# A change to a kernel

A Trainium2 kernel in raw Bass. Each change is traced through the code before it is run; then its result is given, and at the end why.

## The inputs

From the reference program:

~~~python
kernel_name = 'mk_adaln_d1_jaxref_r8_0cb672'
_drawn_inputs = setup_inputs
def setup_inputs(seed: int=0):
    np.random.seed(seed)
    _w = jnp.asarray
    def _L0_attn_setup():
        import jax, jax.numpy as jnp
        import numpy as np
        HEADS = 8
        BLOCK = 32
        key = jax.random.key(seed)
        ks = jax.random.split(key, 4)
        b, n, d, f = (4, 512, 128, 128)
        x = jax.random.normal(ks[0], (b, n, d), dtype=jnp.float32)
        w_qkv = jax.random.normal(ks[1], (3 * d, d), dtype=jnp.float32) * d ** (-0.5)
        w_out = jax.random.normal(ks[2], (d, d), dtype=jnp.float32) * d ** (-0.5)
        b_out = jnp.zeros((d,), dtype=jnp.float32)
        proj = jax.random.normal(ks[3], (HEADS, d // HEADS, f), dtype=jnp.float32) * (d // HEADS) ** (-0.5)
        return {'x': x, 'w_qkv': w_qkv, 'w_out': w_out, 'b_out': b_out, 'proj': proj}
    _L0_attn_in = _L0_attn_setup()
    def _L0_ffn_setup():
        import jax, jax.numpy as jnp
        import numpy as np
        E, D, F, GATE_DIM = (8, 128, 512, 16)
        B, T = (2, 256)
        key = jax.random.key(seed)
        ks = jax.random.split(key, 7)
        s = 0.02
        return {'hidden_states': jax.random.normal(ks[0], (B, T, D), dtype=jnp.float32), 'w_red': jax.random.normal(ks[1], (D, GATE_DIM), dtype=jnp.float32) * s, 'wg': jax.random.normal(ks[2], (E, GATE_DIM), dtype=jnp.float32), 'w1': jax.random.normal(ks[3], (E, D, F), dtype=jnp.float32) * s, 'b1': jax.random.normal(ks[4], (E, F), dtype=jnp.float32) * s, 'w2': jax.random.normal(ks[5], (E, F, D), dtype=jnp.float32) * s, 'b2': jax.random.normal(ks[6], (E, D), dtype=jnp.float32) * s}
    _L0_ffn_in = _L0_ffn_setup()
    _L0_c = _w((lambda *s: np.random.randn(*s).astype(np.float32) * 0.05)(4, 128))
    _L0_wmod = _w((lambda *s: np.random.randn(*s).astype(np.float32) * 0.05)(128, 6 * 128) * 128 ** (-0.5))
    _d = {'L0_attn_x': _L0_attn_in['x'], 'L0_attn_w_qkv': _L0_attn_in['w_qkv'], 'L0_attn_w_out': _L0_attn_in['w_out'], 'L0_attn_b_out': _L0_attn_in['b_out'], 'L0_attn_proj': _L0_attn_in['proj'], 'L0_ffn_w_red': _L0_ffn_in['w_red'], 'L0_ffn_wg': _L0_ffn_in['wg'], 'L0_ffn_w1': _L0_ffn_in['w1'], 'L0_ffn_b1': _L0_ffn_in['b1'], 'L0_ffn_w2': _L0_ffn_in['w2'], 'L0_ffn_b2': _L0_ffn_in['b2'], 'L0_c': _L0_c, 'L0_wmod': _L0_wmod}
    _x0 = _d['L0_attn_x']
    _d['L0_attn_x'] = jax.random.normal(jax.random.fold_in(jax.random.key(seed), 1), (4, 1024, 128), dtype=_x0.dtype)
    del _x0
    return _d
def setup_inputs(seed=0):
    import zlib
    import numpy as np
    out = dict(_drawn_inputs(seed))
    spreads = {'L0_attn_b_out': (0.0, 0.341)}
    factors = {'L0_attn_proj': 8.0,
     'L0_ffn_w_red': 8.0,
     'L0_ffn_wg': 8.0,
     'L0_ffn_w1': 8.0,
     'L0_ffn_b1': 8.0,
     'L0_ffn_w2': 8.0,
     'L0_ffn_b2': 23.641}
    for name, (base, spread) in spreads.items():
        noise = np.random.default_rng([zlib.crc32(name.encode()), seed]).standard_normal(out[name].shape)
        drawn = base * np.exp(spread * noise) if base else spread * noise
        out[name] = jnp.asarray(drawn.astype(out[name].dtype))
    for name, factor in factors.items():
        out[name] = (out[name] * factor).astype(out[name].dtype)
    return out
~~~

## The kernel

This version passes the check below. Parts that the changes do not touch are left out, as marked.

~~~python
from contextlib import ExitStack
import concourse.bass as bass
from concourse import mybir
P = 128
ALU = mybir.AluOpType
ACT = mybir.ActivationFunctionType
AX = mybir.AxisListType
F32 = mybir.dt.float32
F32R = mybir.dt.float32r
BF16 = mybir.dt.bfloat16
I32 = mybir.dt.int32
EPS = 1e-5
def adaln_kernel(nc, x, w_qkv, w_out, b_out, proj, w_red, wg, w1, b1_t, w2, b2, c_cols, wmod, out):
    B, N, D = x.shape
# ... lines 15 to 17 left out
    T = B * N
    NT = T // P
    TG = 4
    GT = TG * P
    NG = T // GT
    GB_ = N // GT
    BLK = 32
    NC = P // BLK
    VW = HD + 1
    HH = H // 2
    FC = F // P
# ... lines 29 to 34 stand in the diff
    BODY = HEAD + (SLOTS - 1 - HEAD) // RING * RING
    R = 3 * D + 1
    assert D == P and FEAT == P and H * HD == P and HH == NC and 2 * HD == BLK
    xf = x.rearrange("b n d -> (b n) d")
    of = out.rearrange("b n d -> (b n) d")
    sorted_rows = nc.dram_tensor("sorted_rows", [DUMMY + P, R], F32, kind="Internal").ap()
    ctx = ExitStack()
    with ctx:
        def sb(name, shape, dt=F32):
            return ctx.enter_context(nc.sbuf_tensor(name, shape, dt))
        def sem(name):
            return ctx.enter_context(nc.semaphore(name))
        x_all = sb("x_all", [P, NT, D])
# ... lines 48 to 55 left out
        wo_g = sb("wo_g", [P, B, P])
        bout_bc = sb("bout_bc", [P, D])
        wmod_sb = sb("wmod_sb", [P, 6 * D])
        cT = sb("cT", [P, B])
        ecT = sb("ecT", [P, B])
        siluT = sb("siluT", [P, B])
# ... lines 62 to 69 stand in the diff
        wg_sq = sb("wg_sq", [E, GD])
        wg_n = sb("wg_n", [E, 4])
        wg_u = sb("wg_u", [E, GD])
        wgT = sb("wgT", [GD, E])
        w_gate = sb("w_gate", [P, E])
# ... lines 75 to 78 left out
        before = sb("before", [P, P], BF16)
# ... lines 80 to 82 left out
        ids = sb("ids", [P, NT])
        pad_rec = sb("pad_rec", [P, R])
# ... lines 85 to 97 left out
        phi = sb("phi", [P, 4, 2, GT])
        a_sb = sb("a_sb", [P, 2, HH, TG, BLK])
        vbd = sb("vbd", [P, TG, H, NC, VW])
        den = sb("den", [P, TG * NC])
        rden = sb("rden", [P, TG * NC])
# ... lines 103 to 114 stand in the diff
        lge = sb("lge", [P, TG, E])
        lgs = sb("lgs", [P, TG])
        score = sb("score", [P, TG])
        cand = sb("cand", [P, TG, E])
        cmax = sb("cmax", [P, TG])
        pick = sb("pick", [P, TG, E], BF16)
        carry = sb("carry", [P, E])
# ... lines 122 to 138 stand in the diff
        endt = sb("endt", [P, 2, E])
        skip = sb("skip", [P, E])
        past = sb("past", [P, SLOTS, E])
        hop = sb("hop", [P, SLOTS, E])
        expf = sb("expf", [P, 2, SLOTS])
        rowf = sb("rowf", [P, 2, SLOTS])
        region0 = sb("region0", [P, E])
        tiles128 = sb("tiles128", [P, NT])
        slot_no = sb("slot_no", [P, SLOTS])
        exp_i = sb("exp_i", [P, SLOTS], I32)
        row_i = sb("row_i", [P, SLOTS], I32)
        carry_i = sb("carry_i", [P, E], I32)
        rin = sb("rin", [P, RING, R])
# ... lines 152 to 158 left out
        tok = sb("tok", [P, RING], I32)
# ... lines 160 to 166 left out
        l_attn = sem("l_attn"); l_mod = sem("l_mod"); l_c = sem("l_c"); l_gate = sem("l_gate"); l_x0 = sem("l_x0"); l_x = sem("l_x")
        l_exp = sem("l_exp")
        c_pool = sem("c_pool"); c_dve = sem("c_dve"); c_mix = sem("c_mix"); c_exp = sem("c_exp"); set_silu = sem("set_silu")
        p_mix = sem("p_mix"); p_cols = sem("p_cols"); p_wv = sem("p_wv"); p_rows = sem("p_rows"); p_turn = sem("p_turn"); p_gate = sem("p_gate")
        set_khi = sem("set_khi"); set_mix = sem("set_mix"); set_cols = sem("set_cols"); set_wv = sem("set_wv"); set_rows = sem("set_rows")
        set_mod = sem("set_mod"); c_mod = sem("c_mod"); set_turn = sem("set_turn"); set_gate = sem("set_gate"); set_wg = sem("set_wg")
        set_perm = sem("set_perm"); c_wg = sem("c_wg"); c_wgr = sem("c_wgr"); set_wog = sem("set_wog"); set_bout = sem("set_bout")
# ... lines 174 to 184 stand in the diff
        f_out = [sem(f"f_out{b}") for b in range(RING)]
        block = ctx.enter_context(nc.Block())
        def pad_region(eng, e):
            row = eng.value_load(carry_i[0:1, e:e + 1], min_val=e * REGION, max_val=e * REGION + T)
            eng.dma_start(sorted_rows[bass.ds(row, P), :], pad_rec[:, :]).then_inc(s_tail, 16)
        @block.sync
        def _(sp):
            sp.dma_start(wqkv_sb[:, :, :], w_qkv.rearrange("(j r) d -> r j d", j=3)).then_inc(l_attn, 16)
            sp.dma_start(proj_bd[:, 0, :], proj.rearrange("h k f -> (h k) f")).then_inc(l_attn, 16)
            xt = xf.rearrange("(t p) d -> p t d", p=P)
            sp.dma_start(x_all[:, 0:TG, :], xt[:, 0:TG, :]).then_inc(l_x0, 16)
            sp.dma_start(cT[:, :], c_cols).then_inc(l_c, 16)
            sp.dma_start(wmod_sb[:, :], wmod).then_inc(l_mod, 16)
            sp.dma_start(wo_sb[:, :], w_out).then_inc(l_gate, 16)
            sp.dma_start(bout_bc[:, :], b_out.rearrange("(a d) -> a d", a=1).partition_broadcast(P)).then_inc(l_gate, 16)
            sp.dma_start(wred_sb[:, :], w_red).then_inc(l_gate, 16)
            sp.dma_start(wg_sb[:, :], wg).then_inc(l_gate, 16)
            sp.dma_start(x_all[:, TG:NT, :], xt[:, TG:NT, :]).then_inc(l_x, 16)
            by_expert = w1b2[:, :].rearrange("p (e f) -> p e f", e=E)
            sp.dma_start(by_expert[:, :, 0:F], w1.rearrange("e d f -> d e f")).then_inc(l_exp, 16)
            sp.dma_start(w2_sb[:, :].rearrange("p (e c d) -> p e c d", e=E, c=FC),
                         w2.rearrange("e (c p) d -> p e c d", p=P)).then_inc(l_exp, 16)
            sp.dma_start(b1_cols[:, :], b1_t).then_inc(l_exp, 16)
# ... lines 208 to 223 stand in the diff
            sp.wait_ge(s_table, 2)
            first_rows = [sp.value_load(row_i[0:1, s:s + 1], min_val=0, max_val=DUMMY) for s in range(RING)]
            sp.wait_ge(s_tail, 16 * (E + 1))
            sp.wait_ge(s_scat, 16 * NT)
            def load_slot(s, b):
                row = sp.value_load(row_i[0:1, bass.ds(s, 1)], min_val=0, max_val=DUMMY)
                sp.dma_start(rin[:, b, :], sorted_rows[bass.ds(row, P), :]).then_inc(f_in[b], 16)
            def reload_slot(s, b):
                sp.wait_ge(f_yd, s - RING + 1)
                load_slot(s, b)
            for s, row in enumerate(first_rows):
                sp.dma_start(rin[:, s, :], sorted_rows[bass.ds(row, P), :]).then_inc(f_in[s], 16)
            with sp.Fori(RING, WHOLE - RING + 1, RING) as s:
# ... lines 237 to 241 left out
        def _(pool):
            g_ = nc.gpsimd
            g_.memset(ident[:, :], 0.0).then_inc(c_pool, 1)
            g_.memset(ones_b[:, :], 1.0).then_inc(c_pool, 1)
            g_.memset(blk_mask[:, :, :], 1.0).then_inc(c_pool, 1)
            g_.memset(neg_half[:, :], -0.5)
            g_.iota(tiles128[:, :], [[P, NT]], base=0, channel_multiplier=0, allow_small_or_imprecise_dtypes=True)
            g_.iota(region0[:, :], [[REGION, E]], base=0, channel_multiplier=0, allow_small_or_imprecise_dtypes=True)
            g_.iota(slot_no[:, :], [[1, SLOTS]], base=0, channel_multiplier=0, allow_small_or_imprecise_dtypes=True)
            g_.iota(rev[:, :], [[-1, E]], base=E, channel_multiplier=0, allow_small_or_imprecise_dtypes=True)
            g_.iota(ids[:, :], [[P, NT]], base=0, channel_multiplier=1,
                    allow_small_or_imprecise_dtypes=True).then_inc(c_pool, 1)
            pool.wait_ge(c_pool, 4)
            g_.affine_select(out=ident[:, :], in_=ident[:, :], compare_op=ALU.not_equal, fill=1.0,
                             base=0, pattern=[[-1, P]], channel_multiplier=1).then_inc(c_pool, 1)
            g_.affine_select(out=before[:, :], in_=ones_b[:, :], compare_op=ALU.is_gt, fill=0.0,
                             base=0, pattern=[[1, P]], channel_multiplier=-1).then_inc(c_pool, 1)
            g_.affine_select(out=blk_mask[:, :, :], in_=blk_mask[:, :, :], compare_op=ALU.is_ge, fill=0.0,
                             base=0, pattern=[[-BLK, NC], [0, VW]], channel_multiplier=1).then_inc(c_pool, 1)
            pool.wait_ge(c_pool, 7)
            g_.affine_select(out=blk_mask[:, :, :], in_=blk_mask[:, :, :], compare_op=ALU.is_ge, fill=0.0,
                             base=BLK - 1, pattern=[[BLK, NC], [0, VW]], channel_multiplier=-1).then_inc(c_pool, 1)
            pool.wait_ge(l_attn, 32)
            g_.affine_select(out=proj_bd[:, 1:H, :], in_=proj_bd[:, 0:1, :].broadcast_to([P, H - 1, FEAT]),
# ... lines 266 to 268 left out
            g_.affine_select(out=proj_bd[:, :, :], in_=proj_bd[:, :, :], compare_op=ALU.is_ge, fill=0.0,
                             base=HD - 1, pattern=[[HD, H], [0, FEAT]], channel_multiplier=-1).then_inc(c_pool, 1)
            def rsqrt(out, in_, done):
                n = in_.shape[0]
                g_.tensor_tensor(out, in_, neg_half[0:n, 0:in_.shape[1]], ALU.pow).then_inc(done, 1)
            def norm1_apply(g):
                pool.wait_ge(l_x, 16)
                pool.wait_ge(s_ln1, 3 * g + 3)
                rsqrt(ln1_rs[:, :], ln1_ve[:, :], s_rs1)
                g_.tensor_tensor(xc[:, :, :], x_all[:, bass.ds(g * TG, TG), :], ln1_mv[:, :, 0:1].broadcast_to([P, TG, D]),
                                 ALU.subtract).then_inc(s_xc, 1)
                pool.wait_ge(s_rs1, g + 1)
                pool.wait_ge(s_xc, g)
                pool.wait_ge(s_xt, g)
                g_.tensor_tensor(xn[:, :, :], xc[:, :, :], ln1_rs[:, :].unsqueeze(2).broadcast_to([P, TG, D]),
                                 ALU.mult).then_inc(s_xn, 1)
            pool.wait_ge(s_ln1, 3)
            rsqrt(ln1_rs[:, :], ln1_ve[:, :], s_rs1)
            def setup_rows():
                pool.wait_ge(set_mod, 1)
                pool.wait_ge(set_turn, 1)
                g_.tensor_tensor(wo_g[:, :, :], woT[:, :].unsqueeze(1).broadcast_to([P, B, P]), mod_bc[:, :, 0, :],
# ... lines 291 to 293 left out
                g_.tensor_tensor(mod_bc[:, :, 0, :], mod_bc[:, :, 0, :],
                                 bout_bc[:, :].unsqueeze(1).broadcast_to([P, B, D]), ALU.mult).then_inc(set_bout, 1)
            def wait_then(s, value):
                pool.wait_ge(s, value)
                pool.sem_inc(seq_pool, 1)
            def residual_base(g, first):
# ... lines 300 to 304 left out
                g_.tensor_tensor(xb[:, :, :], x_all[:, bass.ds(g * TG, TG), :],
                                 mod_bc[:, bass.ds(g // GB_, 1), 0, :].broadcast_to([P, TG, D]), ALU.add).then_inc(s_xb, 1)
            def split_lo(g):
                pool.wait_ge(s_hi, g + 1)
                g_.tensor_tensor(hT_lo[:, bass.ds(g % 2, 1), :].rearrange("p a n -> p (a n)"), hT[:, :],
                                 hT_hi[:, bass.ds(g % 2, 1), :].rearrange("p a n -> p (a n)").bitcast(F32), ALU.subtract).then_inc(s_lo, 1)
            def norm2_scale(g, first):
                pool.wait_ge(s_rs2, g + 1)
                pool.wait_ge(s_nh, g + 1)
                g_.tensor_tensor(h2[:, :, :], h2[:, :, :], ln2_rs[:, :].unsqueeze(2).broadcast_to([P, TG, D]), ALU.mult).then_inc(s_nm, 1)
# ... lines 315 to 360 stand in the diff
                    build_scale(g - 2, firstp2)
                if prev:
                    pool.wait_ge(s_ln2, 3 * g)
                    rsqrt(ln2_rs[:, :], ln2_ve[:, :], s_rs2)
            split_lo(0)
# ... lines 366 to 373 stand in the diff
            residual_base(NG - 1, False)
            scatter(NG - 3)
            pool.wait_ge(s_ln2, 3 * NG)
            rsqrt(ln2_rs[:, :], ln2_ve[:, :], s_rs2)
            build_scale(NG - 2, False)
            scatter(NG - 2)
            build_scale(NG - 1, False)
            scatter(NG - 1)
            def put(s, b):
                wait_then(f_yd, s + 1)
                g_.indirect_dma_start(out=of[:, :], out_offset=bass.IndirectOffsetOnAxis(ap=tok[:, b:b + 1], axis=0),
                                      in_=yo[:, b, :], in_offset=None, bounds_check=T - 1,
                                      oob_is_err=False).then_inc(f_out[b], 16)
            with pool.Fori(0, WHOLE - RING + 1, RING) as s:
# ... lines 388 to 394 left out
        def _(act):
# ... lines 396 to 400 left out
            def exp_head(g, h, between):
                act.wait_ge(s_x, 2 * (H * g + h + 1))
                if not (isinstance(g, int) and g == 0 and h < 2):
                    act.wait_ge(s_phi, 2 * (H * g + h - 1))
                nc.scalar.activation(ebuf[:, h % 2, :, :], x_ps[h % 2], ACT.Relu, scale=-1.0).then_inc(s_neg, 1)
                between()
                act.wait_ge(s_neg, H * g + h + 1)
# ... lines 408 to 414 left out
            def keep_hT(g, first):
# ... lines 416 to 418 left out
                else:
                    act.wait_ge(s_v, g)
                    act.wait_ge(s_lo, g)
                nc.scalar.activation(hT[:, :], t_ps, ACT.Identity, bias=modT[:, 0, bass.ds(g, 1)],
                                     scale=modT[:, 1, bass.ds(g, 1)]).then_inc(s_ht, 1)
            def keep_v(g, first):
# ... lines 425 to 427 left out
                nc.scalar.copy(vals[:, :, :, :].rearrange("p t h d -> p (t h d)"), t_ps).then_inc(s_vs, 1)
            def keep_h2T(g):
                act.wait_ge(s_h2t, g + 1)
                nc.scalar.copy(h2T[:, :, :].rearrange("p t d -> p (t d)"), t_ps if is_last(g) else m_ps).then_inc(s_h2ts, 1)
            def keep_logits(g):
                act.wait_ge(s_lg, g + 1)
                if not (isinstance(g, int) and g == 0):
                    act.wait_ge(s_lgd, g)
                nc.scalar.copy(lg_sb[:, :, :].rearrange("p t e -> p (t e)"), (ps[:, 6, :] if is_last(g) else m_ps)[:, 0:TG * E]).then_inc(s_lgs, 1)
# ... lines 437 to 439 left out
            def step(g, now, prev, prev2, nxt, first=False, first2=False):
                for h in range(H):
                    def older():
                        if h < 2 and prev:
                            keep_a(g - 1, h + 6, first2)
                        if h >= 2 and now:
                            keep_a(g, h - 2, first)
                    if h == 3 and prev2:
                        keep_h2T(g - 2)
                    if h == 4 and prev2:
                        keep_logits(g - 2)
                    if now:
                        exp_head(g, h, older)
                    else:
                        older()
                    if h == 0 and now:
                        keep_v(g, first)
                    if h == 5 and prev2:
                        gate_exp(g - 2)
                    if h == 5 and nxt:
                        keep_hT(g + 1, False)
# ... lines 461 to 463 left out
            step(0, True, False, False, True, first=True)
            step(1, True, True, False, True, first2=True)
            with act.Fori(2, NG - 1) as g:
                step(g, True, True, True, True)
            step(NG - 1, True, True, True, False)
# ... lines 469 to 474 left out
            act.wait_ge(s_table, 1)
# ... lines 476 to 481 left out
            def gelu(s, b):
                e = act.value_load(exp_i[0:1, bass.ds(s, 1)], min_val=0, max_val=E - 1)
                for j in range(FC // 2):
                    act.wait_ge(f_h, 2 * s + j + 1)
                    for i in range(2):
                        c_ = 2 * j + i
                        last = nc.scalar.activation(gT[:, b, c_, :], h_ps[b][:, j, i * P:(i + 1) * P], ACT.Gelu,
                                                    bias=b1_cols[:, bass.ds(e * FC + c_, 1)])
                last.then_inc(f_g, 1)
            act.wait_ge(s_table, 2)
            act.wait_ge(l_exp, 64)
            keep_in(0, 0)
            with act.Fori(0, WHOLE - RING + 1, RING) as s:
# ... lines 495 to 502 left out
        def _(pe):
            mm = nc.tensor.matmul
            def keep_busy(n, bank):
                for _ in range(n):
                    mm(bank, ones_b[:, :], ones_b[:, :].unsqueeze(1).broadcast_to([P, 4, P]), start=True, stop=True)
# ... lines 508 to 514 left out
            def turn_xn(g, first):
                pe.wait_ge(s_xn, g + 1)
                if not first:
                    pe.wait_ge(s_vs, g)
# ... lines 519 to 525 left out
            for j in range(2):
                last = mm(ps[:, 6, 8 * j:8 * j + B], wmod_sb[:, j * D:(j + 1) * D], siluT[:, :], start=True, stop=True)
# ... lines 528 to 548 left out
            def feats(g, h):
                if h == 0:
                    pe.wait_ge(s_lo, g + 1)
                if isinstance(g, int) and g == 0 and h < 2:
                    pe.wait_ge(set_mix, h + 1)
                hi, lo = (part[:, bass.ds(g % 2, 1), :].rearrange("p a n -> p (a n)") for part in (hT_hi, hT_lo))
                for j in range(2):
                    if not (isinstance(g, int) and g == 0 and h < 2):
# ... lines 557 to 560 left out
            def scores(g, h):
                pe.wait_ge(s_phi, 2 * (H * g + h + 1))
                if not (isinstance(g, int) and g == 0 and h == 0):
                    pe.wait_ge(s_asb, H * g + h)
                for t in range(TG):
                    for c_ in range(NC):
                        at = t * P + c_ * BLK
                        last = mm(a_ps[c_ * BLK:(c_ + 1) * BLK, t * BLK:(t + 1) * BLK],
                                  phi[:, h % 4, 1, at:at + BLK], phi[:, h % 4, 0, at:at + BLK], start=True, stop=True)
# ... lines 570 to 580 left out
            def project_out(g, bank=m_ps):
                pe.wait_ge(s_ot, g + 1)
                pe.wait_ge(set_wog, 1)
                for t in range(TG):
                    last = mm(bank[:, t * P:(t + 1) * P], oT[:, t, :], wo_g[:, bass.ds(g // GB_, 1), :].rearrange("p a d -> p (a d)"),
                              start=True, stop=True)
                last.then_inc(s_y, 1)
            def values(g):
                if isinstance(g, int) and g == 0:
# ... lines 590 to 594 left out
            def turn_h2(g, bank=m_ps):
                pe.wait_ge(s_h2, g + 1)
                for t in range(TG):
                    last = nc.tensor.transpose(bank[:, t * P:(t + 1) * P], h2m_of(g)[:, t, :], ident[:, :])
# ... lines 599 to 613 left out
            def step(g, prev, prev2, nxt):
                for h in range(H):
                    feats(g, h)
                    if h == 0:
                        values(g)
                    if h == 3 and prev2:
                        gate(g - 2)
                    if h == 5 and prev:
                        if prev2:
                            pe.wait_ge(s_lgs, g - 1)
                        project_out(g - 1)
                    if h == 7 and prev2:
                        pe.wait_ge(s_x2, g)
                        rank(g - 2)
                    if h < 2 and prev:
                        scores(g - 1, h + 6)
                    if h >= 2:
                        scores(g, h - 2)
                    if isinstance(g, int) and g == 0:
                        if h < B:
                            setup_rows(h)
                        if h == 5:
                            setup_turns()
                        if h == 7:
                            setup_gate()
                    if h == 0 and prev:
                        if isinstance(g, int) and g == 1:
                            pe.wait_ge(set_gate, 1)
                        apply_values(g - 1, 0, isinstance(g, int) and g == 1)
                    if h == 2 and prev2:
                        if not (isinstance(g, int) and g == 2):
                            pe.wait_ge(s_pos, g - 2)
                        pe.wait_ge(s_x2, g - 1)
                        turn_h2(g - 2)
                    if h == 2 and prev:
                        apply_values(g - 1, 1, False)
                    if h == 5 and nxt:
# ... lines 651 to 657 stand in the diff
                scores(NG - 1, H - 2 + half)
                keep_busy(5, x_ps[0][:, 0, :])
                apply_values(NG - 1, half, False)
            pe.wait_ge(s_pos, NG - 2)
            turn_h2(NG - 2)
# ... lines 663 to 665 left out
            pe.wait_ge(s_lgs, NG - 1)
# ... lines 667 to 671 left out
            pe.wait_ge(s_pos, NG - 1)
# ... lines 673 to 685 left out
            def expert_of(s):
                return pe.value_load(exp_i[0:1, bass.ds(s, 1)], min_val=0, max_val=E - 1)
            def outer(s, b, e):
                if not (isinstance(s, int) and s < 2):
                    pe.wait_ge(f_s, 2 * (s - 2) + 1)
                pe.wait_ge(f_g, s + 1)
                for c_ in range(FC):
                    last = mm(ps[:, 6 + b % 2, 0:D], gT[:, b % 2, c_, :], w2_sb[:, bass.ds(e * (FC * D) + c_ * D, D)],
# ... lines 694 to 696 left out
            pe.wait_ge(s_table, 2)
            pe.wait_ge(l_exp, 64)
            pe.wait_ge(s_pos, NG)
# ... lines 700 to 710 left out
            with pe.Fori(HEAD, BODY - RING + 1, RING) as s:
# ... lines 712 to 719 left out
        def _(dve):
            v = nc.vector
            v.memset(pad_rec[:, 0:3 * D], 0.0)
            v.memset(pad_rec[:, 3 * D:R], float(T)).then_inc(c_dve, 1)
            def norm1_stats(g, tiles, first):
# ... lines 725 to 728 left out
                for t in tiles:
                    last = v.bn_stats(ln1_st[:, t, :], x_all[:, bass.ds(g * TG + t, 1), :].rearrange("p a d -> p (a d)"))
                if TG - 1 in tiles:
                    last.then_inc(s_ln1, 1)
            def norm1_moments(g):
                dve.wait_ge(s_ln1, 3 * g + 1)
                dve.sem_inc(seq_dve, 1)
# ... lines 736 to 741 left out
            def split_hi(g, first):
# ... lines 743 to 745 left out
                v.tensor_copy(hT_hi[:, bass.ds(g % 2, 1), :].rearrange("p a n -> p (a n)"), hT[:, :]).then_inc(s_hi, 1)
# ... lines 747 to 755 left out
            dve.wait_ge(s_rs1, 1)
# ... lines 757 to 765 left out
            for i in range(2):
# ... lines 767 to 770 left out
                if i == 0:
                    dve.wait_ge(p_cols, 1)
                    v.tensor_copy(modT[:, 0, :].rearrange("p (b r) -> p b r", b=B), ps[:, 6, 0:B].unsqueeze(2).broadcast_to([P, B, GB_]))
                    v.tensor_scalar(modT[:, 1, :].rearrange("p (b r) -> p b r", b=B), ps[:, 6, 8:8 + B].unsqueeze(2).broadcast_to([P, B, GB_]),
# ... lines 775 to 782 left out
            v.tensor_copy(silu_bc[:, :, :], siluT[:, :].unsqueeze(2).broadcast_to([P, B, P])).then_inc(set_silu, 1)
            v.tensor_copy(carry[:, :], region0[:, :]).then_inc(s_cr, 1)
            v.tensor_copy(vbd[:, :, :, :, HD:VW].rearrange("p t h c o -> p (t h) (c o)"),
                          blk_mask[:, :, 0].unsqueeze(1).broadcast_to([P, TG * H, NC])).then_inc(c_dve, 1)
            def setup_rows(b):
                dve.wait_ge(p_rows, b + 1)
                v.tensor_copy(mod_bc[:, b, :, :].rearrange("p j d -> p (j d)"), m_ps).then_inc(set_rows, 1)
# ... lines 790 to 801 left out
            rows = mod_bc[:, :, 0:4:3, :]
            def setup_mod_a():
                dve.wait_ge(set_rows, B)
                v.tensor_scalar(signs[:, :, :, :], rows, 0.0, 2.0, ALU.is_ge, ALU.mult)
                for j in range(2):
                    last = v.scalar_tensor_tensor(out=mags[:, :, j, :], in0=rows[:, :, j, :], scalar=-1.0, in1=rows[:, :, j, :],
                                                  op0=ALU.mult, op1=ALU.max)
                last.then_inc(c_mod, 1)
            def setup_mod_b():
                v.tensor_scalar(mod_bc[:, :, 2, :], mod_bc[:, :, 2, :], 1.0, None, ALU.add)
                dve.wait_ge(c_mod, 1)
                v.tensor_scalar(mags[:, :, :, :], mags[:, :, :, :], 0.25, None, ALU.max).then_inc(c_mod, 1)
                dve.wait_ge(c_mod, 2)
                for j in range(2):
                    last = v.scalar_tensor_tensor(out=rows[:, :, j, :], in0=signs[:, :, j, :], scalar=-1.0, in1=mags[:, :, j, :],
# ... lines 817 to 826 left out
            def features(g, h):
                if not (isinstance(g, int) and g == 0 and h < 4):
                    dve.wait_ge(s_a, H * g + h - 3)
                for j in range(2):
                    dve.wait_ge(s_exp, 2 * (H * g + h) + j + 1)
                    v.scalar_tensor_tensor(out=phi[:, h % 4, j, :], in0=x_ps[h % 2][:, j, :], scalar=0.0,
                                           in1=ebuf[:, h % 2, j, :], op0=ALU.max, op1=ALU.add).then_inc(s_phi, 1)
            def keep_values(g, c, first):
                dve.wait_ge(s_vs, g + 1)
# ... lines 836 to 849 left out
            def normalise_out(g, half):
                dve.wait_ge(s_nrm, 2 * (2 * g + half) + 2)
                v.tensor_tensor(o_sb[:, :, half, :], o3[:, :, 0:HD], rden[:, :].unsqueeze(2).broadcast_to([P, TG * NC, HD]),
                                ALU.mult).then_inc(s_on, 1)
            def turn_o(g, first):
                dve.wait_ge(s_on, 2 * g + 2)
                if not first:
                    dve.wait_ge(s_y, g)
                v.transpose(oT[:, :, :].rearrange("p t s -> p (t s)"), o_sb[:, :, :, :].rearrange("p u s d -> p (u s d)")).then_inc(s_ot, 1)
# ... lines 859 to 866 stand in the diff
                for t in range(TG):
                    last = v.bn_stats(ln2_st[:, t, :], x2_of(g)[:, t, :])
                last.then_inc(s_ln2, 1)
            def norm2_moments(g):
                dve.wait_ge(s_ln2, 3 * g + 1)
                dve.sem_inc(seq_dve, 1)
# ... lines 873 to 877 left out
            def norm2_center(g, tiles, first):
                if not first:
                    dve.wait_ge(s_h2, g)
                for t in tiles:
                    last = v.scalar_tensor_tensor(out=h2[:, t, :], in0=x2_of(g)[:, t, :], scalar=ln2_mv[:, t, 0:1],
                                                  in1=mod_bc[:, bass.ds(g // GB_, 1), 2, :].rearrange("p a d -> p (a d)"),
                                                  op0=ALU.subtract, op1=ALU.mult)
                if TG - 1 in tiles:
                    last.then_inc(s_nh, 1)
            def norm2_scale_last():
                dve.wait_ge(s_rs2, NG)
                dve.wait_ge(s_nh, NG)
                v.tensor_tensor(h2[:, :, :], h2[:, :, :], ln2_rs[:, :].unsqueeze(2).broadcast_to([P, TG, D]), ALU.mult).then_inc(s_nm, 1)
                dve.wait_ge(s_nm, NG)
                v.tensor_tensor(h2m_of(NG - 1), h2[:, :, :], mod_bc[:, B - 1:B, 1, :].broadcast_to([P, TG, D]),
                                ALU.add).then_inc(s_h2, 1)
            def route_max(g):
                dve.wait_ge(s_lgs, g + 1)
                v.tensor_reduce(top[:, :], lg_sb[:, :, :], AX.X, ALU.max).then_inc(s_rt, 1)
            def route_below(g):
                dve.wait_ge(s_rt, 3 * g + 1)
                v.tensor_tensor(lgd[:, :, :], lg_sb[:, :, :], top[:, :].unsqueeze(2).broadcast_to([P, TG, E]), ALU.subtract).then_inc(s_lgd, 1)
            def route_first(g):
                dve.wait_ge(s_lgd, g + 1)
                v.scalar_tensor_tensor(out=cand[:, :, :], in0=lgd[:, :, :], scalar=0.0,
                                       in1=rev[:, :].unsqueeze(1).broadcast_to([P, TG, E]), op0=ALU.is_ge, op1=ALU.mult).then_inc(s_rt, 1)
# ... lines 904 to 906 left out
                v.tensor_tensor(pick[:, :, :], cand[:, :, :], cmax[:, :].unsqueeze(2).broadcast_to([P, TG, E]),
                                ALU.is_equal).then_inc(s_pick, 1)
            def score_sum(g):
                dve.wait_ge(s_ex, g + 1)
                v.tensor_reduce(lgs[:, :], lge[:, :, :], AX.X, ALU.add).then_inc(s_gs, 1)
            def score_inverse(g, first):
                dve.wait_ge(s_gs, g + 1)
                if not first:
                    dve.wait_ge(s_gbs, g)
                v.reciprocal(score[:, :], lgs[:, :]).then_inc(s_sc, 1)
            def position_rows(g):
                dve.wait_ge(s_rk, g + 1)
                dve.wait_ge(s_cr, g + 1)
                v.tensor_tensor(posf[:, :, :], m_ps[:, 0:TG * E].rearrange("p (t e) -> p t e", e=E),
                                carry[:, :].unsqueeze(1).broadcast_to([P, TG, E]), ALU.add).then_inc(s_ps, 1)
            def position_own(g):
                dve.wait_ge(s_ps, 2 * g + 1)
                v.tensor_tensor(carry[:, :], m_ps[:, TG * E:(TG + 1) * E], carry[:, :], ALU.add).then_inc(s_cr, 1)
                v.tensor_tensor(posr3[:, :, :], posf[:, :, :], pick[:, :, :], ALU.mult).then_inc(s_ps, 1)
            def position_sum(g):
                dve.wait_ge(s_ps, 2 * g + 2)
# ... lines 928 to 936 stand in the diff
                    if isinstance(g, int) and g == 0:
                        if h == 0:
                            setup_norms()
                        if h < B:
# ... lines 941 to 950 left out
                    if h == 0:
                        if prev:
                            normalise_sum(g - 1, 0)
                        if nxt:
                            norm1_stats(g + 1, range(TG // 2), False)
                        if prev:
                            normalise_inverse(g - 1, 0)
                        if nxt:
                            norm1_stats(g + 1, range(TG // 2, TG), False)
                        if prev:
                            normalise_out(g - 1, 0)
                    if h == 2:
                        if prev:
                            normalise_sum(g - 1, 1)
                        if nxt:
                            norm1_moments(g + 1)
                        if prev:
                            normalise_inverse(g - 1, 1)
                        if nxt:
                            norm1_variance(g + 1)
                        if prev:
# ... lines 972 to 976 left out
                    if h == 4:
                        if prev2:
                            route_max(g - 2)
                        keep_values(g, 2, first)
                        if prev2:
                            route_below(g - 2)
                        keep_values(g, 3, first)
                        if prev2:
                            route_first(g - 2)
                    if h == 5 and prev:
                        residual(g - 1)
                    if h == 5 and nxt:
                        split_hi(g + 1, False)
                    if h == 6:
                        if prev2:
                            score_sum(g - 2)
                        if prev:
                            norm2_stats(g - 1)
                        if prev2:
                            score_inverse(g - 2, firstp2)
                        if prev:
                            norm2_moments(g - 1)
                    if h == 7:
                        if prev2:
                            position_rows(g - 2)
                        if prev:
                            norm2_center(g - 1, range(0, 1), firstp)
                        if prev2:
                            position_own(g - 2)
                        if prev:
                            norm2_center(g - 1, range(1, 2), firstp)
                        if prev2:
                            position_sum(g - 2)
                        if prev:
                            norm2_center(g - 1, range(2, TG), firstp)
                        if prev2:
                            position_out(g - 2, firstp2)
            step(0, False, False, True, first=True)
            step(1, True, False, True, firstp=True)
            step(2, True, True, True, firstp2=True)
            with dve.Fori(3, NG - 1) as g:
                step(g, True, True, True)
            step(NG - 1, True, True, False)
            for half in range(2):
                normalise_sum(NG - 1, half)
                normalise_inverse(NG - 1, half)
                normalise_out(NG - 1, half)
            turn_o(NG - 1, False)
# ... lines 1025 to 1047 left out
            v.tensor_copy(carry_i[:, :], carry[:, :]).then_inc(s_table, 1)
            position_out(NG - 1, False)
            v.tensor_tensor(cnt[:, :], carry[:, :], region0[:, :], ALU.subtract).then_inc(s_tab, 1)
            dve.wait_ge(s_tab, 1)
            v.tensor_tensor(full[:, :, :], cnt[:, :].unsqueeze(2).broadcast_to([P, E, NT]),
                            tiles128[:, :].unsqueeze(1).broadcast_to([P, E, NT]), ALU.is_gt).then_inc(s_tab, 1)
            dve.wait_ge(s_tab, 2)
            v.tensor_reduce(nt[:, :], full[:, :, :], AX.X, ALU.add).then_inc(s_tab, 1)
            dve.wait_ge(s_tab, 3)
            v.tensor_scalar(skip[:, :], nt[:, :], -float(P), float(REGION), ALU.mult, ALU.add)
            v.tensor_copy(endt[:, 0, :], nt[:, :]).then_inc(s_tab, 1)
            src, n = 0, 4
            for sh in (1, 2, 4):
                dve.wait_ge(s_tab, n)
                v.tensor_copy(endt[:, 1 - src, 0:sh], endt[:, src, 0:sh])
                v.tensor_tensor(endt[:, 1 - src, sh:E], endt[:, src, sh:E], endt[:, src, 0:E - sh], ALU.add).then_inc(s_tab, 1)
                src, n = 1 - src, n + 1
            dve.wait_ge(s_tab, 7)
            v.tensor_tensor(past[:, :, :], slot_no[:, :].unsqueeze(2).broadcast_to([P, SLOTS, E]),
                            endt[:, src, :].unsqueeze(1).broadcast_to([P, SLOTS, E]), ALU.is_ge).then_inc(s_tab, 1)
            dve.wait_ge(s_tab, 8)
            v.tensor_tensor(hop[:, :, :], past[:, :, :], skip[:, :].unsqueeze(1).broadcast_to([P, SLOTS, E]), ALU.mult)
            v.tensor_reduce(expf[:, 0, :], past[:, :, :], AX.X, ALU.add).then_inc(s_tab, 1)
            dve.wait_ge(s_tab, 9)
            v.tensor_scalar(exp_i[:, :], expf[:, 0, :], float(E - 1), None, ALU.min)
            v.tensor_reduce(rowf[:, 0, :], hop[:, :, :], AX.X, ALU.add).then_inc(s_tab, 1)
            dve.wait_ge(s_tab, 10)
            v.scalar_tensor_tensor(out=rowf[:, 1, :], in0=slot_no[:, :], scalar=float(P), in1=rowf[:, 0, :],
                                   op0=ALU.mult, op1=ALU.add).then_inc(s_tab, 1)
            dve.wait_ge(s_tab, 11)
            v.tensor_scalar(row_i[:, :], rowf[:, 1, :], float(DUMMY), None, ALU.min).then_inc(s_table, 1)
            dve.wait_ge(s_table, 2)
            def expert_of(s):
                return dve.value_load(exp_i[0:1, bass.ds(s, 1)], min_val=0, max_val=E - 1)
            def take_weights(s, b):
                e = dve.value_load(exp_i[0:1, bass.ds(s, 1)], min_val=0, max_val=E - 1)
                v.tensor_copy(w_slot[b], w1b2[:, bass.ds(e * (F + D), F + D)]).then_inc(f_w, 1)
            def finish(s, b, k):
                dve.wait_ge(f_w, s + 1)
                dve.wait_ge(f_y, s + 1)
                v.tensor_tensor(y1[:, b % 2, :], ps[:, 6 + b % 2, 0:D], w_slot[b][:, F:F + D], ALU.add).then_inc(f_s, 1)
                if not (isinstance(s, int) and s < RING):
                    dve.wait_ge(f_out[b], 16 * k)
                v.tensor_copy(tok[:, b:b + 1], rin[:, b, 3 * D:R])
                dve.wait_ge(f_s, 2 * s + 1)
                v.tensor_tensor(y2[:, b % 2, :], y1[:, b % 2, :], rin[:, b, 2 * D:3 * D], ALU.mult).then_inc(f_s, 1)
                dve.wait_ge(f_s, 2 * s + 2)
# ... lines 1095 to 1103 left out
            with dve.Fori(HEAD + 1, BODY - RING + 2, RING) as s:
# ... lines 1105 to 1131 left out
~~~

## The check

Each version is built for the chip and then run in the instruction-level simulator with its race detector on. The run must end, and the outputs must be finite and agree with the reference within bounds. A version can fail by a data race, a semaphore race, a deadlock, NaN or inf, wrong values, a read of memory that it has not written, or a refusal by the build. The simulator fills memory that was never written with NaN and refuses most reads of bytes that still belong to an earlier tile.

## Change 1, to the kernel above

~~~diff
--- before.py
+++ after.py
@@ -29,6 +29,7 @@
     REGION = T + P
     DUMMY = E * REGION
     SLOTS = NT + E - 1
+    RECS = 3
     RING = 6
     WHOLE = SLOTS // RING * RING
     HEAD = RING - 1
@@ -62,8 +63,6 @@
         silu_bc = sb("silu_bc", [P, B, P])
         modT = sb("modT", [P, 2, NG])
         mod_bc = sb("mod_bc", [P, B, 4, D])
-        signs = sb("signs", [P, B, 2, D])
-        mags = sb("mags", [P, B, 2, D])
         wred_sb = sb("wred_sb", [P, GD])
         wredT = sb("wredT", [GD, P])
         wg_sb = sb("wg_sb", [E, GD])
@@ -103,12 +102,10 @@
         o_sb = sb("o_sb", [P, TG * NC, 2, HD])
         oT = sb("oT", [P, TG, P])
         xb = sb("xb", [P, TG, D])
-        x2 = sb("x2", [P, TG, D])
         ln2_st = sb("ln2_st", [P, TG, 6])
         ln2_mv = sb("ln2_mv", [P, TG, 2])
         ln2_rs = sb("ln2_rs", [P, TG])
         h2 = sb("h2", [P, TG, D])
-        h2m = sb("h2m", [P, TG, D])
         h2T = sb("h2T", [P, TG, P])
         top = sb("top", [P, TG])
         lgd = sb("lgd", [P, TG, E])
@@ -122,17 +119,23 @@
         posf = sb("posf", [P, TG, E])
         posr3 = sb("posr3", [P, TG, E])
         posr = sb("posr", [P, TG])
-        pos = sb("pos", [P, TG], I32)
+        pos = sb("pos", [P, RECS, TG], I32)
         lg_sb = sb("lg_sb", [P, TG, E])
-        rec = sb("rec", [P, TG, R])
-        rec_last = phi[:, :, :, :].rearrange("p a b n -> p (a b n)")[:, 0:TG * R].rearrange("p (t r) -> p t r", t=TG)
-        pos_last = sb("pos_last", [P, TG], I32)
+        rec = sb("rec", [P, RECS, TG * R])
+        signs = rec[:, 2, 0:2 * B * D].rearrange("p (b j d) -> p b j d", b=B, j=2)
+        mags = rec[:, 1, 0:2 * B * D].rearrange("p (b j d) -> p b j d", b=B, j=2)
+        def rec_of(g):
+            if isinstance(g, int):
+                return rec[:, g % RECS, :].rearrange("p (t r) -> p t r", t=TG)
+            return rec[:, bass.ds(g % RECS, 1), :].rearrange("p a (t r) -> p (a t) r", t=TG)
+        def pos_of(g):
+            return pos[:, bass.ds(g % RECS, 1), :].rearrange("p a t -> p (a t)")
         def is_last(g):
             return isinstance(g, int) and g == NG - 1
         def x2_of(g):
-            return rec_last[:, :, D:2 * D] if is_last(g) else x2[:, :, :]
+            return rec_of(g)[:, :, D:2 * D]
         def h2m_of(g):
-            return rec_last[:, :, 0:D] if is_last(g) else h2m[:, :, :]
+            return rec_of(g)[:, :, 0:D]
         cnt = sb("cnt", [P, E])
         full = sb("full", [P, E, NT])
         nt = sb("nt", [P, E])
@@ -174,11 +177,11 @@
         s_x = sem("s_x"); s_a = sem("s_a"); s_av = sem("s_av"); s_y = sem("s_y"); s_xt = sem("s_xt")
         s_v = sem("s_v"); s_h2t = sem("s_h2t"); s_lg = sem("s_lg"); s_rk = sem("s_rk")
         s_exp = sem("s_exp"); s_asb = sem("s_asb"); s_ht = sem("s_ht"); s_h2ts = sem("s_h2ts"); s_ex = sem("s_ex")
-        s_neg = sem("s_neg"); s_xb = sem("s_xb"); s_rec = sem("s_rec"); s_gbs = sem("s_gbs"); s_scat = sem("s_scat")
+        s_neg = sem("s_neg"); s_xb = sem("s_xb"); s_gbs = sem("s_gbs"); s_scat = sem("s_scat")
         s_phi = sem("s_phi"); s_ln1 = sem("s_ln1"); s_xn = sem("s_xn"); s_vbd = sem("s_vbd"); s_nrm = sem("s_nrm")
         s_on = sem("s_on"); s_ot = sem("s_ot"); s_x2 = sem("s_x2"); s_ln2 = sem("s_ln2"); s_h2 = sem("s_h2")
         s_rt = sem("s_rt"); s_pick = sem("s_pick"); s_sc = sem("s_sc"); s_lgd = sem("s_lgd"); s_ps = sem("s_ps"); s_pos = sem("s_pos")
-        s_hi = sem("s_hi"); s_lo = sem("s_lo"); s_vs = sem("s_vs"); s_nh = sem("s_nh"); s_lgs = sem("s_lgs"); s_ids = sem("s_ids"); s_xc = sem("s_xc"); s_nm = sem("s_nm"); s_gs = sem("s_gs"); s_pr = sem("s_pr"); f_s = sem("f_s"); seq_pool = sem("seq_pool"); seq_dve = sem("seq_dve"); seq_sp = sem("seq_sp"); s_rs1 = sem("s_rs1"); s_rs2 = sem("s_rs2"); s_tab = sem("s_tab"); s_cr = sem("s_cr"); s_table = sem("s_table"); s_tail = sem("s_tail")
+        s_hi = sem("s_hi"); s_lo = sem("s_lo"); s_vs = sem("s_vs"); s_nh = sem("s_nh"); s_lgs = sem("s_lgs"); s_ids = sem("s_ids"); s_xc = sem("s_xc"); s_nm = sem("s_nm"); s_gs = sem("s_gs"); s_pr = sem("s_pr"); f_s = sem("f_s"); seq_pool = sem("seq_pool"); seq_dve = sem("seq_dve"); s_rs1 = sem("s_rs1"); s_rs2 = sem("s_rs2"); s_tab = sem("s_tab"); s_cr = sem("s_cr"); s_table = sem("s_table"); s_tail = sem("s_tail")
         f_in = [sem(f"f_in{b}") for b in range(RING)]
         f_t = sem("f_t"); f_table = sem("f_table"); f_ts = sem("f_ts"); f_w = sem("f_w"); f_h = sem("f_h"); f_g = sem("f_g")
         f_y = sem("f_y"); f_yd = sem("f_yd");
@@ -208,16 +211,6 @@
             sp.dma_start(by_expert[:, :, F:F + D], b2.rearrange("(a e) f -> a e f", a=1).partition_broadcast(P)).then_inc(l_exp, 16)
             sp.wait_ge(c_dve, 1)
             sp.dma_start(sorted_rows[DUMMY:DUMMY + P, :], pad_rec[:, :]).then_inc(s_tail, 16)
-            def copy_record(g, first):
-                sp.wait_ge(s_h2, g + 1)
-                sp.sem_inc(seq_sp, 1)
-                if not first:
-                    sp.wait_ge(s_scat, 16 * TG * g)
-                sp.dma_start(rec[:, :, 0:D], h2m[:, :, :]).then_inc(s_rec, 16)
-                sp.dma_start(rec[:, :, D:2 * D], x2[:, :, :]).then_inc(s_rec, 16)
-            copy_record(0, True)
-            with sp.Fori(1, NG - 1) as g:
-                copy_record(g, False)
             sp.wait_ge(s_table, 1)
             for e in range(E // 2):
                 pad_region(sp, e)
@@ -315,46 +308,44 @@
                 pool.wait_ge(s_nm, g + 1)
                 if not first:
                     pool.wait_ge(s_h2t, g)
-                    pool.wait_ge(s_rec, 32 * g)
-                g_.tensor_tensor(h2m[:, :, :], h2[:, :, :], mod_bc[:, bass.ds(g // GB_, 1), 1, :].broadcast_to([P, TG, D]),
+                g_.tensor_tensor(h2m_of(g), h2[:, :, :], mod_bc[:, bass.ds(g // GB_, 1), 1, :].broadcast_to([P, TG, D]),
                                  ALU.add).then_inc(s_h2, 1)
             def build_scale(g, first):
                 pool.wait_ge(s_sc, g + 1)
-                if not first and not is_last(g):
-                    wait_then(s_scat, 16 * TG * g)
-                if is_last(g):
-                    pool.wait_ge(s_h2, NG)
-                to = rec_last if is_last(g) else rec
+                to = rec_of(g)
                 g_.tensor_copy(to[:, :, 3 * D:3 * D + 1], ids[:, bass.ds(g * TG, TG)].unsqueeze(2)).then_inc(s_ids, 1)
                 g_.tensor_tensor(to[:, :, 2 * D:3 * D], mod_bc[:, bass.ds(g // GB_, 1), 3, :].broadcast_to([P, TG, D]),
                                  score[:, :].unsqueeze(2).broadcast_to([P, TG, D]), ALU.mult).then_inc(s_gbs, 1)
-            def scatter(g):
-                pool.wait_ge(s_pos, g + 1)
-                pool.wait_ge(s_gbs, g + 1)
-                pool.wait_ge(s_ids, g + 1)
-                if is_last(g):
-                    pool.wait_ge(s_h2, NG)
-                else:
-                    wait_then(s_rec, 32 * (g + 1))
-                rows, rows_at = (rec_last, pos_last) if is_last(g) else (rec, pos)
-                for t in range(TG):
+            def scatter(g, tiles=range(TG)):
+                if 0 in tiles:
+                    pool.wait_ge(s_pos, g + 1)
+                    pool.wait_ge(s_gbs, g + 1)
+                    pool.wait_ge(s_ids, g + 1)
+                    pool.wait_ge(s_h2, g + 1)
+                for t in tiles:
                     g_.indirect_dma_start(out=sorted_rows[:, :],
-                                          out_offset=bass.IndirectOffsetOnAxis(ap=rows_at[:, t:t + 1], axis=0),
-                                          in_=rows[:, t, :], in_offset=None).then_inc(s_scat, 16)
+                                          out_offset=bass.IndirectOffsetOnAxis(ap=pos[:, g % RECS, t:t + 1], axis=0),
+                                          in_=rec[:, g % RECS, t * R:(t + 1) * R], in_offset=None).then_inc(s_scat, 16)
             def step(g, nxt=False, prev=False, prev2=False, prev3=False, firstp=False, firstp2=False):
                 if prev2:
                     norm2_scale(g - 2, firstp2)
                 if prev3:
-                    scatter(g - 3)
+                    scatter(g - 3, [0])
                 if prev:
                     residual_base(g - 1, firstp)
+                if prev3:
+                    scatter(g - 3, [1])
                 if nxt:
                     norm1_apply(g + 1)
+                if prev3:
+                    scatter(g - 3, [2])
                 if isinstance(g, int) and g == 0:
                     pool.wait_ge(c_wg, 3)
                     rsqrt(wg_n[:, 2:3], wg_n[:, 1:2], c_wgr)
                 if nxt:
                     split_lo(g + 1)
+                if prev3:
+                    scatter(g - 3, [3])
                 if isinstance(g, int) and g == 0:
                     setup_rows()
                 if prev2:
@@ -366,8 +357,7 @@
             step(0, nxt=True)
             step(1, nxt=True, prev=True, firstp=True)
             step(2, nxt=True, prev=True, prev2=True, firstp2=True)
-            step(3, nxt=True, prev=True, prev2=True, prev3=True)
-            with pool.Fori(4, NG - 1) as g:
+            for g in range(3, NG - 1):
                 step(g, nxt=True, prev=True, prev2=True, prev3=True)
             step(NG - 1, prev=True, prev2=True, prev3=True)
             norm2_scale(NG - 2, False)
@@ -651,7 +641,7 @@
                         turn_xn(g + 1, False)
             step(0, False, False, True)
             step(1, True, False, True)
-            with pe.Fori(2, NG - 1) as g:
+            for g in range(2, NG - 1):
                 step(g, True, True, True)
             step(NG - 1, True, True, False)
             for half in range(2):
@@ -859,8 +849,9 @@
             def residual(g):
                 dve.wait_ge(s_y, g + 1)
                 dve.wait_ge(s_xb, g + 1)
-                if not (isinstance(g, int) and g == 0) and not is_last(g):
-                    dve.wait_ge(s_rec, 32 * g)
+                if not (isinstance(g, int) and g < RECS):
+                    dve.wait_ge(s_scat, 16 * TG * (g - RECS + 1))
+                    dve.sem_inc(seq_dve, 1)
                 v.tensor_tensor(x2_of(g), (t_ps if is_last(g) else m_ps).rearrange("p (t d) -> p t d", t=TG), xb[:, :, :], ALU.add).then_inc(s_x2, 1)
             def norm2_stats(g):
                 dve.wait_ge(s_x2, g + 1)
@@ -928,9 +919,7 @@
                 v.tensor_reduce(posr[:, :], posr3[:, :, :], AX.X, ALU.add).then_inc(s_pr, 1)
             def position_out(g, first):
                 dve.wait_ge(s_pr, g + 1)
-                if not first and not is_last(g):
-                    dve.wait_ge(s_scat, 16 * TG * g)
-                v.tensor_copy((pos_last if is_last(g) else pos)[:, :], posr[:, :]).then_inc(s_pos, 1)
+                v.tensor_copy(pos_of(g), posr[:, :]).then_inc(s_pos, 1)
             def step(g, prev, prev2, nxt, first=False, firstp=False, firstp2=False):
                 for h in range(H):
                     features(g, h)
~~~

### Trace

1. The diff, hunk by hunk.
- `RECS = 3` is added.
- `signs`, `mags`, `x2`, `h2m` and `pos_last` go.
- `pos` becomes `[P, 3, TG]` and `rec` becomes `[P, 3, TG*R]`.
- `signs` and `mags` become views of rec slots 2 and 1. `rec_of`, `pos_of`, `x2_of` and `h2m_of` select slot g % 3.
- `s_rec` and `seq_sp` go, and so does `copy_record` on SP.
- Pool: `norm2_scale` loses its `s_rec` wait. `build_scale` loses its `s_scat` wait and its last-group `s_h2` wait. `scatter` takes tiles and waits on `s_h2`. `step` spreads the four scatters out.
- The Pool and PE loops are unrolled.
- DVE: `residual` waits on `s_scat` instead of `s_rec`, and `position_out` drops its `s_scat` wait.

2. Sizes. T = 4096, NT = 32, TG = 4, NG = 8, E = 8, R = 385. A rec slot is 1540 floats, or 6160 bytes, so three take 18480. Removed: 4096 + 4096 + 2048 + 2048 + 6160 + 16 + 16 = 18480. Added: 18480 + 48. The growth is 48 bytes per partition. Declarations are left out, so the total cannot be formed, but the growth is small.

3. Do the setup aliases collide with records? `signs` takes floats 0..1023 of slot 2, and `mags` the same range of slot 1. The printed setup writes and reads them on DVE in step 0. Slot 1 is first written as a record by `residual(1)` in DVE step 2, slot 2 by `residual(2)` in step 3. `residual` waits on `s_y`, and `project_out` waits on `set_wog`. Pool produces that from `mod_bc` after `pool.wait_ge(set_mod, 1)`. Some increments of this setup are left out. The printed chain places record use after setup.

4. Are the views legal? For a register g, `rec[:, bass.ds(g % RECS, 1), :]` is `[P, 1, 1540]`, and `"p a (t r) -> p (a t) r"` gives `[P, 4, 385]` with a of size 1. Partitions stay in dim 0, elements are fp32, and the access stays in its slot. For g = 6 the slot is 0; for g = 7 it is 1. Pool's g is always an int now, so `pos[:, g % RECS, t:t + 1]` and `rec[:, g % RECS, t*R:(t+1)*R]` are static `[P,1]` and `[P,385]`. These are sound.

5. Is every record field written before its scatter? `residual` fills D:2D, `norm2_scale` fills 0:D and increments `s_h2`, and `build_scale` fills 2D:3D+1 with `s_gbs` and `s_ids`. `scatter` waits on `s_pos`, `s_gbs`, `s_ids` and `s_h2`, all at g + 1. The `s_h2` chain runs through `s_nm`, `s_nh` and `s_x2`, so x2 is covered. For g = 7, `norm2_scale_last` increments `s_h2` on DVE, and the same wait covers it. The dropped last-group wait in `build_scale` concerned disjoint columns.

6. Do the unrolled loops alter a count? PE at g = 2 now skips `pe.wait_ge(s_pos, g - 2)`, formerly a wait for 0. Pool at g = 3..6 uses the same arguments. In DVE's Fori at g = 3, `residual(2)` has a register g and waits for 16·4·(2−3+1) = 0, which is met at once. At g = 4 `residual(3)` waits for 64, at g = 6 `residual(5)` for 192. The int calls `residual(6)` and `residual(7)` wait for 256 and 320.

7. Can that wait deadlock? `residual(3)`, DVE step 4, needs scatter(0), which Pool issues in step 3. Its last tile follows `split_lo(4)`, which needs `s_hi` from `split_hi(4)` in DVE step 3. No cycle appears. `residual(7)` needs scatter(4) from Pool step 7. That step's `norm1_apply` and `split_lo` are off because `nxt` is false, so nothing there waits on `residual(7)`.

8. Which increments of `s_scat` can meet the 64? Scatter(0) gives four increments of 16. Is scatter(1) held until DVE has seen 64? It waits on `s_pos >= 2`, given by `position_out(1)` at DVE step 3, h = 7, and on `s_h2`, `s_gbs` and `s_ids` at 2. None depends on scatter(0) having finished; the old `wait_then(s_scat, 16 * TG * g)` in `build_scale` is gone.

9. Worse, Pool step 4 runs `norm2_scale(2)`, then `scatter(1, [0])`, then `residual_base(3)`, whose `tensor_tensor` increments `s_xb` to 4. `residual(3)` performs `dve.wait_ge(s_xb, g + 1)`, which is 4, before the `s_scat` wait. So on every schedule a fifth DMA has already been issued on `s_scat` when DVE tests for 64. Up to 80 can arrive, and 64 need not mean scatter(0).

10. Does one Pool queue close this? The Trainium skill, in "DMA: Bandwidth & Descriptors", says that up to 16 SDMA engines finish independently, that two in-flight DMAs sharing a semaphore can let a later one's early completions fill the count, and that each in-flight slot needs its own semaphore. Same-queue placement does not make two DMAs in flight complete in issue order across the 16 SDMA engines. So scatter(1) tile 0 can stand in for unfinished parts of scatter(0) tile 3.

11. Did the old code permit this? In the old `build_scale(g)` the wait for 64·g preceded scatter(g), so 64·g was the full total issued. SP's copy wait also preceded scatter(g), which needed `s_rec` of that copy. Final waits are totals (`16 * NT`), and ring buffers use separate `f_in[b]` and `f_out[b]`. The new wait is the first printed one on a DMA semaphore with later increments outstanding.

12. What rests on it? `residual(3)` overwrites slot 0 columns D:2D, which scatter(0) tile 3 may still be reading. Without that wait as proof, `position_out(3)`, `build_scale(3)` and `norm2_scale(3)` overwrite pos and rec slot 0 unordered too. The ambiguous wait comes before all these writes. The trips up to `residual(7)` repeat it: there 320 is tested once scatter(4) is issued, and scatter(5), after `residual_base(7)`, may join in.

13. Other reuse. `norm2_scale` keeps `s_h2t >= g`, so the PE transpose reads are done before the slot returns. The readers of x2 in slot g − 3 are on DVE and behind `s_nh`. These hold.

14. Weighing. Shapes, space, field coverage and progress hold. The fault is the partial `s_scat` threshold, present on every schedule from `residual(3)`, and the memory overwrite is its consequence. The forecast is that the detector reports a wait that increments of different scatters can meet. The doubt is whether it treats DMAs of one Pool queue as completing in order; if it does, the version would pass.

Verdict before the run: it fails with a semaphore race (chance of passing: 27 in 100).

### Result

The version failed with a semaphore race.

~~~text
SemaphoreRace: DVE (I-5586) waits for semaphore $150 s_scat >= 64, which can be met by Pool (I-496) (incremented it to 16), Pool (I-504) (incremented it to 32), Pool (I-515) (incremented it to 48), Pool (I-520) (incremented it to 64) and also by Pool (I-520) (incremented it to 64), Pool (I-538) (incremented it to 80), Pool (I-546) (incremented it to 96), Pool (I-557) (incremented it to 112): on hardware the wait may pass after either.
~~~

## Trying a fix

Steps 8 to 10 found it: `s_scat >= 64` in `residual(3)` is also met by I-520, I-538, I-546 and I-557, `scatter(0)` tile 3 and `scatter(1)` tiles 0 to 2. Every `scatter` must follow its predecessor's full count; Pool can supply that without more semaphores or unrolling DVE.

~~~diff
--- before.py
+++ after.py
@@ -323,4 +323,6 @@
                     pool.wait_ge(s_ids, g + 1)
                     pool.wait_ge(s_h2, g + 1)
+                    if g > 0:
+                        wait_then(s_scat, 16 * TG * g)
                 for t in tiles:
                     g_.indirect_dma_start(out=sorted_rows[:, :],
~~~

Pool now waits for 64·g, the total issued so far, before tile 0 of `scatter(g)`. Increments beyond a threshold that DVE tests therefore come after all those it counts. The new wait needs only DMAs already issued, so no cycle arises, and space is unchanged. The remaining risk is a second fault in a left-out use of the shared record slots, or an objection to the zero threshold in `residual(2)`; both look less likely than a pass. Chance of passing: 82 in 100.

The patched version passed the check.

The pass confirms that each `s_scat` threshold is now unambiguous to the checker, that nothing deadlocks, and that no second fault shows; the patched version was not run on a chip. The patch cures the fault but adds more order than slot reuse needs. "Every `scatter` must follow its predecessor's full count" is too strong: that is one sufficient order. DMAs of neighbouring groups no longer overlap, and Pool may wait before tile 0.

## Why change 1 failed

The rule that decides the case: an increment that a `>=` wait did not count is safe if it is ordered after the wait, or after all the increments that the wait counted. Tiles 0 to 2 of `scatter(1)` were ordered after neither. The DMA page of the Trainium skill gives the reason: DMAs in flight together need not finish in issue order, and their partial completions can fill one count.

Before the change, `wait_then(s_scat, 16 * TG * g)` in `build_scale` held back the scatters of each group between the first and the last until all earlier ones had landed; the last group had buffers of its own.

By the DMA page a chip can be harmed (not run): `residual(3)` could overwrite D:2D while a row is still being read.

The trace in hindsight. Steps 8 to 10 decided it. Step 9's "Up to 80 can arrive" is false: tiles 1 and 2 of `scatter(1)` can also be issued before DVE tests 64, while tile 3 stands behind `split_lo(5)`, which needs `split_hi(5)`, issued on DVE after `residual(3)`. The ceiling is 112. The result settles the doubt in step 14: the checker does not take DMAs of Pool's queue as completing in order. Step 3 rested partly on left-out setup lines. The patched version keeps one semaphore, which suffices because no two groups' scatters are in flight together.

To carry over. When a change turns one record buffer into a ring and lets DMAs of several slots be in flight, check each threshold on their shared semaphore: a value below the total that may already be issued does not prove which slot's transfers finished, unless the later transfers are ordered after those that the value counts.
